# A change to a kernel

A Trainium2 kernel in raw Bass. Each change is traced through the code before it is run; then its result is given, and at the end why.

## The inputs

The reference program's inputs, by name, type and shape:

~~~text
x: float32 [32, 128, 128]
cond_1024: float32 [32, 128]
L0_cond_Wx: float32 [128, 512]
L0_cond_Wh: float32 [128, 512]
L0_cond_b: float32 [512]
L0_ffn_norm_weight: float32 [128]
L0_ffn_router_w: float32 [8, 128]
L0_ffn_sw1: float32 [128, 512]
L0_ffn_sb1: float32 [512]
L0_ffn_sw2: float32 [512, 128]
L0_ffn_sb2: float32 [128]
L0_ffn_ew1: float32 [8, 128, 512]
L0_ffn_eb1: float32 [8, 512]
L0_ffn_ew2: float32 [8, 512, 128]
L0_ffn_eb2: float32 [8, 128]
~~~

## The kernel

This version passes the check below. Parts that the changes do not touch are left out, as marked.

~~~python
import concourse.bass as bass
from concourse import mybir
from contextlib import ExitStack
F32 = mybir.dt.float32
F32R = mybir.dt.float32r
I32 = mybir.dt.int32
BF16 = mybir.dt.bfloat16
F16 = mybir.dt.float16
ALU = mybir.AluOpType
ACT = mybir.ActivationFunctionType
AX = mybir.AxisListType
N = 32
T = 128
D = 128
HID = 512
E = 8
X = E + 1
KT = HID // 128
GATES = 4
GS = 128 // N
# ... lines 21 to 27 stand in the diff
ZB = 3
OPEN = LAG + 1
OPEN_WEIGHT = 1
WRING = 5
RING = 6
H_SCALE = 2.0 ** 12
WH_SCALE = 2.0 ** 14
WH_LEAST = 2.0 ** -40
EPS_RMS = 1e-8
EPS_TOP = 1e-6
ROW_B1 = 0
ROW_B2 = ROW_B1 + TILES
# ... lines 40 to 45 stand in the diff
class Segment:
    def __init__(self, ffn, lstm, base, start=LEAD, lead=LEAD, last=False, has_final=True):
# ... lines 48 to 59 stand in the diff
        for l in self.steps:
            if self.transposes_x(l):
                self.spare.append("x_next")
            if l == self.stats_at:
# ... lines 64 to 66 left out
            if l == start + 1 and ffn is not None:
                self.spare.append("comb")
            if l == start + 3 and has_final:
                self.spare.append("final")
    def tiles_at(self, l):
# ... lines 72 to 78 stand in the diff
    def held_back(self, l):
        return [j for j in self.first_layer(l)[-1:] if j < TILES - 1]
    def beside(self, l):
        return self.held_back(l - 1) + ([2] if self.ffn is not None and l == self.start else [])
    def taken_on(self, l):
        opened = range(3, OPEN) if self.ffn is not None and l == self.start else []
        return [*opened, *(j for j in self.first_layer(l) if j not in self.held_back(l))]
    def weighed_at(self, l):
        return [j // KT - 1 for j in self.tiles_at(l) if j >= KT and j % KT == 0]
# ... lines 88 to 107 stand in the diff
        def sb(name, shape, dt=F32):
            return ctx.enter_context(nc.sbuf_tensor(name, shape, dt))
# ... lines 110 to 113 left out
        x_chunk = sb("x_chunk", [128, GS, D])
        x_t = sb("x_t", [D, TOK])
        x_res = sb("x_res", [128, GS, D])
        out_sb = sb("out_sb", [128, GS, D])
# ... lines 118 to 130 left out
        hs = sb("hs", [128, (STEPS + LEAD) * N])
# ... lines 132 to 139 left out
        nw_scaled = sb("nw_scaled", [128, 1])
        rw_scaled = sb("rw_scaled", [128, E])
        ident, ones = sb("ident", [128, 128]), sb("ones", [128, 1])
        before = sb("before", [128, E, E])
        minus_half = sb("minus_half", [128, NG])
        stats = sb("stats", [128, NG, 1 + 3 * E])
        raw_logits = sb("raw_logits", [128, NG, E])
        var, rms = sb("var", [128, NG]), sb("rms", [128, NG])
        logits, probs = sb("logits", [128, NG, E]), sb("probs", [128, NG, E])
        above, equal = sb("above", [128, NG, E, E]), sb("equal", [128, NG, E, E])
# ... lines 150 to 158 stand in the diff
        w_hi = sb("w_hi", [128, X, 2, HID], F32R)
        w_lo = sb("w_lo", [128, X, 2, HID], F32R)
        h_full = [sb(f"h_full{s}", [128, TOK]) for s in range(RING)]
        h_hi = [sb(f"h_hi{s}", [128, TOK], F32R) for s in range(RING)]
        h_lo = [sb(f"h_lo{s}", [128, TOK], F32R) for s in range(RING)]
        weighted = [sb(f"weighted{s}", [128, TOK]) for s in range(2)]
        acc = sb("acc", [128, TOK])
        summed = sb("summed", [128, TOK])
        gate_ps = [ps(f"gate_ps{s}") for s in range(2)]
        z_ps = [ps(f"z_ps{s}") for s in range(ZB)]
        eo_ps = [ps(f"eo_ps{s}") for s in range(2)]
        spare_ps = ps("spare_ps")
# ... lines 171 to 174 left out
        s_w = [sem(f"w_dma{x_}") for x_ in range(X)]
        s_x = sem("x_chunk_dma")
        s_given_in = sem("given_dma")
        s_res = sem("x_res_dma")
        s_out = sem("out_dma")
# ... lines 180 to 184 left out
        s_bias = sem("bias_in_bank")
# ... lines 186 to 189 left out
        s_spare = sem("spare_written")
        s_spare_read = sem("spare_read")
# ... lines 192 to 201 left out
        s_w_hi = sem("w_hi_done")
        s_w_split = sem("w_split_done")
        s_z = sem("z_done")
        s_hf = sem("h_full_done")
        s_hi = sem("h_hi_done")
        s_lo = sem("h_lo_done")
        s_l2 = sem("h_used")
        s_wt = sem("weighted_done")
        s_acc = sem("acc_done")
        s_sq = sem("h_sq_done")
        s_copied = sem("lead_copied")
        s_raw = sem("raw_logits_done")
        s_var = sem("var_done")
        s_rms = sem("rms_done")
        s_logits = sem("logits_done")
        s_probs = sem("probs_done")
        s_route = sem("route_step")
        s_xhi = sem("xn_hi_done")
        s_xlo = sem("xn_lo_done")
        s_comb = sem("comb_done")
        s_total = sem("total_done")
        s_norm = sem("comb_step")
        s_masked = sem("ties_masked")
# ... lines 225 to 231 stand in the diff
        PARAM_STEPS = 7
        block = ctx.enter_context(nc.Block())
# ... lines 234 to 269 stand in the diff
            sp.dma_start(given[0:N, :], cond).then_inc(s_given_in, 16)
            sp.dma_start(given[N:, :], b.rearrange("(g p) -> g p", p=128)).then_inc(s_given_in, 16)
            load_x(0)
            for r, src in rows:
                sp.dma_start(params_in[r:r + src.shape[0], :], src).then_inc(s_params_in, 16)
            def load_expert(n):
                w1, w2 = (sw1, sw2) if n == 0 else (ew1[n - 1], ew2[n - 1])
                sp.dma_start(w_raw[n % WRING][:, 0, :], w1).then_inc(s_w[n], 16)
                sp.dma_start(w_raw[n % WRING][:, 1, :].rearrange("p (j o) -> p j o", j=KT),
                             w2.rearrange("(j p) o -> p j o", p=128)).then_inc(s_w[n], 16)
            for n in range(WRING):
                load_expert(n)
            def segment(g):
                if not g.tail and not g.last:
                    sp.wait_ge(s_spare, g.use("x_first") + 1 if g.first else g.base)
                    load_x(g.lstm + 1)
# ... lines 286 to 305 stand in the diff
            sp.wait_ge(s_spare_read, FINAL_USE + 1)
            store(CHUNKS - 1)
            sp.wait_ge(s_out, 16 * CHUNKS)
        @block.gpsimd
        def _(pool):
# ... lines 311 to 323 left out
            ordered(nc.gpsimd.affine_select(out=before[:, :, :], in_=before[:, :, :], compare_op=ALU.is_gt,
                                            fill=0.0, base=0, pattern=[[1, E], [-1, E]], channel_multiplier=0))
            nc.gpsimd.memset(minus_half[:, :], -0.5).then_inc(s_consts, 1)
            pool.wait_ge(s_consts, 3)
            def segment(g):
# ... lines 329 to 364 stand in the diff
            act.dma_start(wh_raw[:, :], Wh).then_inc(s_wh_in, 16)
# ... lines 366 to 378 stand in the diff
            nc.scalar.mul(wx[:, 0:S], wx_raw[:, 0:S], unit[:, UNIT_WX_HALF:UNIT_WX_HALF + 1])
            nc.scalar.mul(wx[:, S:], wx_raw[:, S:], unit[:, UNIT_WX:UNIT_WX + 1]).then_inc(s_wx, 1)
# ... lines 381 to 383 left out
            def squares(g, k):
                act.wait_ge(s_hs, g.step(GS * (k + 1)))
                if k == 0 and not g.first:
                    act.wait_ge(s_copied, g.lstm)
# ... lines 388 to 400 stand in the diff
                        s = g.step(l)
                        act.wait_ge(s_gates, s + 1)
# ... lines 403 to 410 stand in the diff
                        relu(g.ffn, j)
                    if g.opens(l) and not g.first:
                        relu(g.lstm, 0)
# ... lines 414 to 430 stand in the diff
            run(act, segment)
        @block.vector
        def _(dve):
# ... lines 434 to 443 left out
            nc.vector.tensor_reduce(row_max[:, :], wh_raw[:, :], AX.X, ALU.max, apply_absolute_value=True).then_inc(s_row_max, 1)
# ... lines 445 to 450 left out
            for column, factor in ((UNIT_WH, WH_SCALE), (UNIT_WH_HALF, WH_SCALE / 2), (UNIT_WX, WH_SCALE * H_SCALE),
                                   (UNIT_WX_HALF, WH_SCALE * H_SCALE / 2)):
                nc.vector.tensor_scalar(unit[:, column:column + 1], wh_top_inv[:, :], factor, None, ALU.mult).then_inc(s_unit, 1)
            nc.vector.tensor_scalar(unit[:, UNIT_TANH:UNIT_TANH + 1], wh_top[:, :], 1.0 / (WH_SCALE * H_SCALE), None, ALU.mult).then_inc(s_unit, 1)
# ... lines 455 to 457 left out
            nc.vector.tensor_scalar(b_cols[:, GATES - 1:], eo_ps[1][:, N + GATES - 1:N + GATES], unit[:, UNIT_WX:UNIT_WX + 1], None, ALU.mult).then_inc(s_bcols, 1)
# ... lines 459 to 462 left out
            nc.vector.tensor_scalar(h_init[:, :], eo_ps[1][:, 0:N], H_SCALE, None, ALU.mult).then_inc(s_given, 1)
            dve.wait_ge(s_wh, 1)
            wh_step(nc.vector.tensor_copy(wh_parts[:, 0, :], wh[:, :]))
            nc.vector.tensor_tensor(wh_parts[:, 1, :], wh[:, :], wh_parts[:, 0, :], ALU.subtract).then_inc(s_wh, 1)
            def prepare_params(l):
                if l == 1:
                    dve.wait_ge(s_spare, intro.use("params") + 1)
                    nc.vector.tensor_copy(params[:, :], spare_ps[:, 0:ROWS]).then_inc(s_spare_read, 1)
                    dve.wait_ge(s_spare_read, intro.use("params") + 1)
# ... lines 472 to 478 left out
                if l == 4:
                    param_step(nc.vector.tensor_tensor(rw_rest[:, 1, :], rw_rest[:, 0, :], rw_parts[:, 1, :], ALU.subtract))
# ... lines 481 to 542 stand in the diff
                        take_spare(g, l)
                    if g.has_step(l):
# ... lines 545 to 549 left out
                        nc.vector.scalar_tensor_tensor(uv[:, :, :], now[:, 0:2, :], 1.0, now[:, 3:5, :], ALU.add, ALU.mult).then_inc(s_uv, 1)
                        dve.wait_ge(s_uv, s + 1)
                        nc.vector.scalar_tensor_tensor(nxt[:, GATES, :], uv[:, 1, :], 0.5, uv[:, 0, :], ALU.mult, ALU.add).then_inc(s_c, 1)
                        nc.vector.tensor_scalar(o_scaled[:, :], now[:, 2, :], 1.0, H_SCALE / 2, ALU.add, ALU.mult).then_inc(s_o, 1)
# ... lines 554 to 562 left out
                    if g.has_step(l):
                        dve.wait_ge(s_tanh_c, s + 1)
                        dve.wait_ge(s_o, s + 1)
                        cols = slice(l * N, (l + 1) * N)
                        nc.vector.tensor_tensor(h_a[:, cols], o_scaled[:, :], tanh_c[:, :], ALU.mult).then_inc(s_ha, 1)
                        nc.vector.tensor_tensor(hs[:, cols], o_scaled[:, :], tanh_c[:, :], ALU.mult).then_inc(s_hs, 1)
                        dve.wait_ge(s_hs, s + 1)
                        nc.vector.tensor_tensor(h_b[:, cols], hs[:, cols], h_a[:, cols], ALU.subtract).then_inc(s_h, 1)
                    if g.first:
                        take_spare(g, l)
                    if l == g.start + 3 and g.has_final:
# ... lines 574 to 596 stand in the diff
                    for n in g.weighed_at(l):
                        weigh(g.ffn, n)
                    if g.opens(l):
                        for j in range(0 if g.first else 1, 2):
                            split(g.lstm, j)
# ... lines 602 to 608 stand in the diff
            def to_spare(g_use):
                wait(pe, s_spare_read, g_use)
# ... lines 611 to 624 stand in the diff
                bank = gate_ps[(l // GS) % 2]
                if g.first and l == 0:
                    pe.wait_ge(s_wh, 1)
                    pe.wait_ge(s_given, 1)
                    for k in range(GATES):
                        c0 = k * 128
                        last = nc.tensor.matmul(bank[:, c0:c0 + N], wh[:, k * D:(k + 1) * D], h_init[:, :], start=False, stop=False,
                                                skip_group_check=True)
                    last.then_inc(s_gates, 1)
# ... lines 634 to 637 left out
                cols = slice(prev * N, (prev + 1) * N)
                wait(pe, s_ha, s)
                for h, parts in ((h_a, (0, 1)), (h_b, (0,))):
                    for k in range(GATES):
                        c0 = k * 128 + (l % GS) * N
                        for w in parts:
                            if h is h_b and k == 0 and w == 0:
                                wait(pe, s_h, s)
                            last = nc.tensor.matmul(bank[:, c0:c0 + N], wh_parts[:, w, k * D:(k + 1) * D], h[:, cols], start=False,
# ... lines 647 to 684 stand in the diff
                    pe.wait_ge(s_consts, 1)
                    for bank in gate_ps:
                        last = nc.tensor.matmul(bank[:, :], opener[:, 0:128], opener[:, :], start=True, stop=True)
                    last.then_inc(s_opened, 1)
                    pe.wait_ge(s_consts, 2)
                    pe.wait_ge(s_row_max, 1)
                    nc.tensor.transpose(eo_ps[0][:, 0:128], row_max[:, 0:1].broadcast_to([128, 128]), ident[:, :]).then_inc(s_setup_ps, 1)
                    pe.wait_ge(s_given_in, 32)
                    nc.tensor.transpose(eo_ps[1][:, 0:N + GATES], given[:, :], ident[0:N + GATES, 0:N + GATES]).then_inc(s_setup_ps, 1)
                    transpose_x(0, g.use("x_first"))
# ... lines 695 to 701 stand in the diff
                    if g.first and l == 0:
                        pe.wait_ge(s_params_in, 6 * 16)
                        to_spare(g.use("params"))
                        nc.tensor.transpose(spare_ps[:, 0:ROWS], params_in[:, :], ident[0:ROWS, 0:ROWS]).then_inc(s_spare, 1)
# ... lines 706 to 716 stand in the diff
                        if OPEN <= j + LAG < TILES:
                            layer1(g.ffn, j + LAG)
                        layer2(g, j)
# ... lines 720 to 733 stand in the diff
                            nc.tensor.matmul(spare_ps[:, c0 + 1:c0 + 1 + 3 * E], h_a[:, cols], parts, start=True, stop=False)
                            last = nc.tensor.matmul(spare_ps[:, c0 + 1:c0 + 1 + 3 * E], h_b[:, cols], parts, start=False, stop=True)
                        last.then_inc(s_spare, 1)
# ... lines 737 to 743 stand in the diff
            run(pe, segment)
            final(CHUNKS - 1, FINAL_USE)
# ... lines 746 to 765 left out
~~~

## The check

Each version is built for the chip and then run in the instruction-level simulator with its race detector on. The run must end, and the outputs must be finite and agree with the reference within bounds. A version can fail by a data race, a semaphore race, a deadlock, NaN or inf, wrong values, a read of memory that it has not written, or a refusal by the build. The simulator fills memory that was never written with NaN and refuses most reads of bytes that still belong to an earlier tile.

## Change 1, to the kernel above

~~~diff
--- before.py
+++ after.py
@@ -21,7 +21,7 @@
 STEPS = 16
 TOK = STEPS * N
 NG = STEPS // GS
-CHUNKS = T // STEPS
+CHUNKS = T // STEPS + 1
 TILES = X * KT
 LEAD = 4
 LAG = 3
@@ -40,6 +40,16 @@
 ROW_NW = ROW_B2 + X
 ROW_RW = ROW_NW + 1
 ROWS = ROW_RW + E
+def steps_in(c):
+    return STEPS // 2 if isinstance(c, int) and c in (0, CHUNKS - 1) else STEPS
+def tokens(c):
+    return steps_in(c) * N
+def groups(c):
+    return steps_in(c) // GS
+def first_step(c):
+    return 0 if isinstance(c, int) and c == 0 else c * STEPS - STEPS // 2
+def first_group(c):
+    return 0 if isinstance(c, int) and c == 0 else c * NG - NG // 2
 def wait(eng, sem, value):
     if not isinstance(value, int) or value > 0:
         eng.wait_ge(sem, value)
@@ -48,12 +58,16 @@
         self.ffn, self.lstm, self.base = ffn, lstm, base
         self.first, self.last, self.tail = ffn is None, last, lstm is None
         self.has_final = has_final
-        self.start, self.end = start, STEPS + lead
-        self.before = STEPS + start
+        self.size = STEPS if lstm is None else steps_in(lstm)
+        self.start, self.end = start, self.size + lead
+        self.before = (steps_in(ffn) if ffn is not None else 0) + start
         self.steps = range(start, self.end)
-        self.stats_at, self.scale_at = (None, None) if self.tail else (STEPS, STEPS + 1)
+        self.stats_at, self.scale_at = (None, None) if self.tail else (self.size, self.size + 1)
         later = 0 if self.first else 1
-        self.take_stats_at, self.take_scale_at = (None, None) if self.tail else (STEPS + later, STEPS + 1 + later)
+        self.take_stats_at, self.take_scale_at = (None, None) if self.tail else (self.size + later, self.size + 1 + later)
+        self.split_xn_at = None if self.tail else self.size + 1 if self.first else self.end - 2
+        self.copy_at = start + 1 if start < LEAD or self.size < STEPS else 2 * GS
+        self.squares_at = [STEPS - 6, STEPS - 4, STEPS - 2, STEPS] if self.size == STEPS else [self.size - 2, self.size]
         self.spare = []
         if self.first:
             self.spare += ["x_first", "params"]
@@ -72,7 +86,8 @@
         if self.ffn is None or l < self.start:
             return range(0)
         work = [j + sum(OPEN <= k + LAG < TILES for k in range(j)) for j in range(TILES)]
-        per_step = (2 * TILES - OPEN + OPEN_WEIGHT) / (self.end - self.start)
+        n = self.end - self.start
+        per_step = max((2 * TILES - OPEN + OPEN_WEIGHT) / n, (work[TILES - LAG - 1] + 1) / (n - 1))
         return [j for j in range(TILES) if int(work[j] / per_step) == l - self.start]
     def first_layer(self, l):
         return [j + LAG for j in self.tiles_at(l) if OPEN <= j + LAG < TILES]
@@ -88,20 +103,20 @@
     def opens(self, l):
         return not self.tail and l == self.end - 1
     def has_step(self, l):
-        return not self.tail and not (self.last and l >= STEPS)
+        return not self.tail and not (self.last and l >= self.size)
     def transposes_x(self, l):
-        return not self.tail and not self.last and l == STEPS - GS
+        return not self.tail and not self.last and l == self.size - GS
     def starts_gates(self, l):
-        return not self.tail and l % GS == 1 and not (self.last and l // GS + 1 >= NG)
+        return not self.tail and l % GS == 1 and not (self.last and l // GS + 1 >= self.size // GS)
     def primes(self, l):
         k = l // GS + 1
-        if self.tail or (self.last and k >= NG) or l % GS not in (2, 3):
+        if self.tail or (self.last and k >= self.size // GS) or l % GS not in (2, 3):
             return None
         return k, range(0, 2) if l % GS == 2 else range(2, GATES)
     def use(self, name):
         return self.base + self.spare.index(name)
     def step(self, l):
-        return self.lstm * STEPS + l
+        return first_step(self.lstm) + l
 def adaln_ffn_kernel(nc, x, cond, Wx, Wh, b, nw, rw, sw1, sb1, sw2, sb2, ew1, eb1, ew2, eb2, out):
     ctx = ExitStack()
     with ctx:
@@ -150,9 +165,9 @@
         rank, chosen = sb("rank", [128, NG, E]), sb("chosen", [128, NG, E])
         total_eps, eps_top, minus_one = (sb(name, [128, NG]) for name in ("total_eps", "eps_top", "minus_one"))
         total, total_inv = sb("total", [128, NG]), sb("total_inv", [128, NG])
-        comb = sb("comb", [128, E, NG])
+        comb = sb("comb", [128, E * NG])
         comb_rows = sb("comb_rows", [E * NG, 128])
-        comb_bc = sb("comb_bc", [128, E, TOK])
+        comb_bc = sb("comb_bc", [128, E * TOK])
         xn = sb("xn", [128, TOK])
         xn_hi, xn_lo = sb("xn_hi", [128, TOK], F32R), sb("xn_lo", [128, TOK], F32R)
         w_raw = [sb(f"w_raw{x_}", [128, 2, HID]) for x_ in range(WRING)]
@@ -225,7 +240,6 @@
         s_row = sem("comb_rows_dma")
         s_bc = [sem(f"comb_bc_dma{s}") for s in range(2)]
         ROUTE = 4
-        SQUARES_AT = [STEPS - 6, STEPS - 4, STEPS - 2, STEPS]
         UNITS = 9
         UNIT_WH, UNIT_WH_HALF, UNIT_WX, UNIT_WX_HALF, UNIT_TANH = range(5)
         WH_STEPS = 3
@@ -234,36 +248,43 @@
         FIRST_LEAD = 2
         intro = Segment(None, 0, 0, start=0, lead=FIRST_LEAD, has_final=False)
         early = Segment(0, 1, len(intro.spare), start=FIRST_LEAD, has_final=False)
-        loop_base = early.base + len(early.spare)
-        loop_uses = len(Segment(1, 2, 0).spare)
-        LOOP_END = CHUNKS - 2
+        second = Segment(1, 2, early.base + len(early.spare))
+        loop_base = second.base + len(second.spare)
+        loop_uses = len(second.spare)
+        LOOP_START, LOOP_END = 2, CHUNKS - 3
         def looped(i):
-            return Segment(i, i + 1, (i - 1) * loop_uses + loop_base)
-        late = Segment(CHUNKS - 2, CHUNKS - 1, loop_base + (LOOP_END - 1) * loop_uses, last=True)
+            return Segment(i, i + 1, (i - LOOP_START) * loop_uses + loop_base)
+        peeled = Segment(LOOP_END, LOOP_END + 1, loop_base + (LOOP_END - LOOP_START) * loop_uses)
+        late = Segment(CHUNKS - 2, CHUNKS - 1, peeled.base + len(peeled.spare), lead=STEPS + LEAD - steps_in(CHUNKS - 1), last=True)
         outro = Segment(CHUNKS - 1, None, late.base + len(late.spare))
         FINAL_USE = outro.base + len(outro.spare)
         def run(eng, segment):
             segment(intro)
             segment(early)
-            with eng.Fori(1, LOOP_END) as i:
+            segment(second)
+            with eng.Fori(LOOP_START, LOOP_END) as i:
                 segment(looped(i))
+            segment(peeled)
             segment(late)
             segment(outro)
         comb_dram = nc.dram_tensor("comb_scratch", (CHUNKS, E * TOK), F32, kind="Internal").ap()
-        def by_step(tile):
-            return tile[:, :].rearrange("p (g t n) -> p g t n", g=NG, t=GS)
-        def by_group(tile):
-            return tile[:, :].rearrange("p (t n g) -> p g t n", t=GS, n=N)
-        x_by_chunk = x.rearrange("n (c g t) d -> c n g (t d)", g=NG, t=GS)
-        out_by_chunk = out.rearrange("n (c g t) d -> c n g (t d)", g=NG, t=GS)
+        def by_step(tile, c):
+            return tile[:, 0:tokens(c)].rearrange("p (g t n) -> p g t n", t=GS, n=N)
+        def by_group(tile, c):
+            return tile[:, 0:tokens(c)].rearrange("p (t n g) -> p g t n", t=GS, n=N)
+        def chunk_of(a, c):
+            if steps_in(c) < STEPS:
+                return a[:, first_step(c):first_step(c) + steps_in(c), :].rearrange("n (g t) d -> n g (t d)", t=GS)
+            whole = a[:, STEPS // 2:T - STEPS // 2, :].rearrange("n (c g t) d -> c n g (t d)", g=NG, t=GS)
+            return whole[c - 1]
         @block.sync
         def _(sp):
             def load_x(c):
-                sp.dma_start(x_chunk[:, :, :].rearrange("p t d -> p (t d)"), x_by_chunk[c]).then_inc(s_x, 16)
+                sp.dma_start(x_chunk[0:N * groups(c), :, :].rearrange("p t d -> p (t d)"), chunk_of(x, c)).then_inc(s_x, 16)
             def load_residual(c):
-                sp.dma_start(x_res[:, :, :].rearrange("p t d -> p (t d)"), x_by_chunk[c]).then_inc(s_res, 16)
+                sp.dma_start(x_res[0:N * groups(c), :, :].rearrange("p t d -> p (t d)"), chunk_of(x, c)).then_inc(s_res, 16)
             def store(c):
-                sp.dma_start(out_by_chunk[c], out_sb[:, :, :].rearrange("p t d -> p (t d)")).then_inc(s_out, 16)
+                sp.dma_start(chunk_of(out, c), out_sb[0:N * groups(c), :, :].rearrange("p t d -> p (t d)")).then_inc(s_out, 16)
             rows = [(ROW_B1, sb1.rearrange("(j p) -> j p", p=128)), (ROW_B1 + KT, eb1.rearrange("e (j p) -> (e j) p", p=128)),
                     (ROW_B2, sb2.rearrange("(a p) -> a p", a=1)), (ROW_B2 + 1, eb2),
                     (ROW_NW, nw.rearrange("(a p) -> a p", a=1)), (ROW_RW, rw)]
@@ -286,20 +307,21 @@
                 for l in g.steps:
                     if l == g.start + 1 and g.ffn is not None:
                         sp.wait_ge(s_spare_read, g.use("comb") + 1)
-                        sp.dma_start(comb_dram[g.ffn].rearrange("(r t) -> r t", t=128), comb_rows[:, :]).then_inc(s_row, 16)
+                        rows, half_width = E * groups(g.ffn), E // 2 * tokens(g.ffn)
+                        sp.dma_start(comb_dram[g.ffn, 0:rows * 128].rearrange("(r t) -> r t", t=128), comb_rows[0:rows, :]).then_inc(s_row, 16)
                         sp.wait_ge(s_row, (g.ffn + 1) * 16)
                         for half in range(2):
                             wait(sp, s_wt, g.ffn * X - (0 if half else E // 2))
-                            sp.dma_start(comb_bc[:, half * E // 2:(half + 1) * E // 2, :].rearrange("p e t -> p (e t)"),
-                                         comb_dram[g.ffn, half * E // 2 * TOK:(half + 1) * E // 2 * TOK].partition_broadcast(128)
+                            part = slice(half * half_width, (half + 1) * half_width)
+                            sp.dma_start(comb_bc[:, part], comb_dram[g.ffn, part].partition_broadcast(128)
                                          ).then_inc(s_bc[half], 16)
                     if l == g.start + 3 and g.ffn is not None:
                         if g.has_final:
                             sp.wait_ge(s_spare_read, g.use("final") + 1)
                             store(g.ffn - 1)
                         load_residual(g.ffn)
-                    n = WRING + l // 2 - 1
-                    if g.first and l % 2 == 0 and WRING <= n < X:
+                    n = WRING + l
+                    if g.first and n < X:
                         sp.wait_ge(s_w_split, 2 * (n - WRING + 1))
                         load_expert(n)
             run(sp, segment)
@@ -329,36 +351,40 @@
                 for l in g.steps:
                     if l == g.take_stats_at:
                         pool.wait_ge(s_var, g.lstm + 1)
-                        nc.gpsimd.tensor_tensor(rms[:, :], var[:, :], minus_half[:, :], ALU.pow).then_inc(s_rms, 1)
+                        ng = groups(g.lstm)
+                        nc.gpsimd.tensor_tensor(rms[:, 0:ng], var[:, 0:ng], minus_half[:, 0:ng], ALU.pow).then_inc(s_rms, 1)
                         pool.wait_ge(s_rms, g.lstm + 1)
                         pool.wait_ge(s_raw, g.lstm + 1)
-                        nc.gpsimd.tensor_tensor(logits[:, :, :], raw_logits[:, :, :],
-                                                rms[:, :].unsqueeze(2).broadcast_to([128, NG, E]), ALU.mult).then_inc(s_logits, 1)
+                        nc.gpsimd.tensor_tensor(logits[:, 0:ng, :], raw_logits[:, 0:ng, :],
+                                                rms[:, 0:ng].unsqueeze(2).broadcast_to([128, ng, E]), ALU.mult).then_inc(s_logits, 1)
                     if l == g.start and g.ffn is not None:
                         pool.wait_ge(s_total, g.ffn + 1)
-                        nc.gpsimd.tensor_tensor(total_eps[:, :], total[:, :], eps_top[:, :], ALU.add).then_inc(s_norm, 1)
+                        ng = groups(g.ffn)
+                        nc.gpsimd.tensor_tensor(total_eps[:, 0:ng], total[:, 0:ng], eps_top[:, 0:ng], ALU.add).then_inc(s_norm, 1)
                         pool.wait_ge(s_norm, g.ffn * 2 + 1)
-                        nc.gpsimd.tensor_tensor(total_inv[:, :], total_eps[:, :], minus_one[:, :], ALU.pow).then_inc(s_norm, 1)
+                        nc.gpsimd.tensor_tensor(total_inv[:, 0:ng], total_eps[:, 0:ng], minus_one[:, 0:ng], ALU.pow).then_inc(s_norm, 1)
                         pool.wait_ge(s_norm, g.ffn * 2 + 2)
-                        nc.gpsimd.tensor_tensor(comb[:, :, :].rearrange("p e g -> p g e"), chosen[:, :, :],
-                                                total_inv[:, :].unsqueeze(2).broadcast_to([128, NG, E]), ALU.mult).then_inc(s_comb, 1)
+                        nc.gpsimd.tensor_tensor(comb[:, 0:E * ng].rearrange("p (e g) -> p g e", e=E), chosen[:, 0:ng, :],
+                                                total_inv[:, 0:ng].unsqueeze(2).broadcast_to([128, ng, E]), ALU.mult).then_inc(s_comb, 1)
                     for n in g.weighed_at(l):
                         if n > 0:
                             pool.wait_ge(s_wt, g.ffn * X + n + 1)
                             wait(pool, s_acc, g.ffn * E + n - 1)
-                            nc.gpsimd.tensor_tensor(acc[:, :], acc[:, :], weighted[n % 2][:, :], ALU.add).then_inc(s_acc, 1)
+                            width = tokens(g.ffn)
+                            nc.gpsimd.tensor_tensor(acc[:, 0:width], acc[:, 0:width], weighted[n % 2][:, 0:width], ALU.add).then_inc(s_acc, 1)
                     if g.opens(l):
                         pool.wait_ge(s_route, g.lstm * ROUTE + 2)
-                        nc.gpsimd.tensor_tensor(equal[:, :, :, :], equal[:, :, :, :],
-                                                before[:, :, :].unsqueeze(1).broadcast_to([128, NG, E, E]), ALU.mult).then_inc(s_masked, 1)
+                        ng = groups(g.lstm)
+                        nc.gpsimd.tensor_tensor(equal[:, 0:ng, :, :], equal[:, 0:ng, :, :],
+                                                before[:, :, :].unsqueeze(1).broadcast_to([128, ng, E, E]), ALU.mult).then_inc(s_masked, 1)
                         pool.wait_ge(s_masked, g.lstm * 2 + 1)
-                        nc.gpsimd.tensor_tensor(above[:, :, :, :], above[:, :, :, :], equal[:, :, :, :], ALU.add).then_inc(s_masked, 1)
+                        nc.gpsimd.tensor_tensor(above[:, 0:ng, :, :], above[:, 0:ng, :, :], equal[:, 0:ng, :, :], ALU.add).then_inc(s_masked, 1)
                     if l == g.end - 1 and g.ffn is not None and not g.tail:
                         pool.wait_ge(s_wt, (g.ffn + 1) * X)
                         pool.wait_ge(s_acc, (g.ffn + 1) * E - 1)
                         if g.has_final:
                             pool.wait_ge(s_spare, g.use("final") + 1)
-                        nc.gpsimd.tensor_tensor(by_group(summed), by_step(acc), by_step(weighted[(X - 1) % 2]), ALU.add).then_inc(s_acc, 1)
+                        nc.gpsimd.tensor_tensor(by_group(summed, g.ffn), by_step(acc, g.ffn), by_step(weighted[(X - 1) % 2], g.ffn), ALU.add).then_inc(s_acc, 1)
             run(pool, segment)
         @block.scalar
         def _(act):
@@ -366,13 +392,13 @@
             act.dma_start(wx_raw[:, :], Wx).then_inc(s_wx_in, 16)
             act.wait_ge(s_consts, 2)
             nc.scalar.mul(gates[0][:, GATES, :], ident[:, 0:N], 0.0).then_inc(s_zero_c, 1)
-            def evacuate_x(use):
+            def evacuate_x(c, use):
                 act.wait_ge(s_spare, use + 1)
-                nc.scalar.copy(by_step(x_t), by_group(spare_ps)).then_inc(s_spare_read, 1)
+                nc.scalar.copy(by_step(x_t, c), by_group(spare_ps, c)).then_inc(s_spare_read, 1)
             def start_gates(group):
                 nc.scalar.copy(gate_ps[group % 2][:, :].rearrange("p (g c) -> p g c", g=GATES),
                                b_cols[:, :].unsqueeze(2).broadcast_to([128, GATES, 128])).then_inc(s_bias, 1)
-            evacuate_x(intro.use("x_first"))
+            evacuate_x(0, intro.use("x_first"))
             act.wait_ge(s_wx_in, 16)
             act.wait_ge(s_unit, UNITS)
             S = (GATES - 1) * D
@@ -388,13 +414,13 @@
                 cols = slice(k * 128, (k + 1) * 128)
                 nc.scalar.activation(h_sq[:, cols], hs[:, cols], ACT.Square).then_inc(s_sq, 1)
             def relu(c, j):
-                J = c * TILES + j
+                J, width = c * TILES + j, tokens(c)
                 act.wait_ge(s_z, J + 1)
                 wait(act, s_l2, J - RING + 1)
                 bias = params[:, ROW_B1 + j:ROW_B1 + j + 1]
                 if j % 2 == 0:
-                    nc.scalar.activation(h_hi[j % RING][:, :], z_ps[j % ZB][:, :], ACT.Relu, bias=bias)
-                nc.scalar.activation(h_full[j % RING][:, :], z_ps[j % ZB][:, :], ACT.Relu, bias=bias).then_inc(s_hf, 1)
+                    nc.scalar.activation(h_hi[j % RING][:, 0:width], z_ps[j % ZB][:, 0:width], ACT.Relu, bias=bias)
+                nc.scalar.activation(h_full[j % RING][:, 0:width], z_ps[j % ZB][:, 0:width], ACT.Relu, bias=bias).then_inc(s_hf, 1)
             def segment(g):
                 for l in g.steps:
                     if g.has_step(l):
@@ -403,8 +429,8 @@
                         nc.scalar.activation(gates[l % 2][:, 0:GATES, :],
                                              gate_ps[(l // GS) % 2][:, :].rearrange("p (g t n) -> p g t n", g=GATES, n=N)[:, :, l % GS, :],
                                              ACT.Tanh, scale=unit[:, UNIT_TANH:UNIT_TANH + 1]).then_inc(s_gates_act, 1)
-                    if not g.tail and l in SQUARES_AT:
-                        squares(g, SQUARES_AT.index(l))
+                    if not g.tail and l in g.squares_at:
+                        squares(g, g.squares_at.index(l))
                     if g.starts_gates(l):
                         start_gates(l // GS + 1)
                     for j in g.beside(l):
@@ -414,17 +440,17 @@
                     if g.has_step(l):
                         act.wait_ge(s_c, s + 1)
                         nc.scalar.activation(tanh_c[:, :], gates[(l + 1) % 2][:, GATES, :], ACT.Tanh, scale=0.5).then_inc(s_tanh_c, 1)
-                    if g.first and l < 2 * X:
-                        n, w = l // 2, l % 2
-                        act.wait_ge(s_w[n], 32)
-                        nc.scalar.copy(w_hi[:, n, w, :], w_raw[n % WRING][:, w, :]).then_inc(s_w_hi, 1)
+                    if g.first and l < X:
+                        act.wait_ge(s_w[l], 32)
+                        for w in range(2):
+                            nc.scalar.copy(w_hi[:, l, w, :], w_raw[l % WRING][:, w, :]).then_inc(s_w_hi, 1)
                     if g.transposes_x(l):
-                        evacuate_x(g.use("x_next"))
+                        evacuate_x(g.lstm + 1, g.use("x_next"))
                     for j in g.taken_on(l):
                         relu(g.ffn, j)
                     if l == g.scale_at:
                         act.wait_ge(s_logits, g.lstm + 1)
-                        nc.scalar.activation(probs[:, :, :], logits[:, :, :], ACT.Sigmoid).then_inc(s_probs, 1)
+                        nc.scalar.activation(probs[:, 0:groups(g.lstm), :], logits[:, 0:groups(g.lstm), :], ACT.Sigmoid).then_inc(s_probs, 1)
                     if g.opens(l):
                         for j in range(0 if g.first else 1, 2):
                             relu(g.lstm, j)
@@ -481,62 +507,69 @@
                     last = param_step(nc.vector.tensor_copy(rw_parts[:, 2, :], rw_rest[:, 1, :]))
                     assert last == PARAM_STEPS
             def split(c, j):
-                J = c * TILES + j
+                J, width = c * TILES + j, tokens(c)
                 dve.wait_ge(s_hf, J + 1)
                 if j % 2:
-                    nc.vector.tensor_copy(h_hi[j % RING][:, :], h_full[j % RING][:, :]).then_inc(s_hi, 1)
+                    nc.vector.tensor_copy(h_hi[j % RING][:, 0:width], h_full[j % RING][:, 0:width]).then_inc(s_hi, 1)
                     dve.wait_ge(s_hi, c * (TILES // 2) + j // 2 + 1)
-                nc.vector.tensor_tensor(h_lo[j % RING][:, :], h_full[j % RING][:, :],
-                                        h_hi[j % RING][:, :].bitcast(F32), ALU.subtract).then_inc(s_lo, 1)
+                nc.vector.tensor_tensor(h_lo[j % RING][:, 0:width], h_full[j % RING][:, 0:width],
+                                        h_hi[j % RING][:, 0:width].bitcast(F32), ALU.subtract).then_inc(s_lo, 1)
             def weigh(c, n):
                 dve.wait_ge(s_l2, c * TILES + (n + 1) * KT)
+                width = tokens(c)
                 b2 = params[:, ROW_B2 + n:ROW_B2 + n + 1]
                 if n == 0:
                     wait(dve, s_acc, c * E)
-                    nc.vector.tensor_scalar(acc[:, :], eo_ps[0][:, :], b2, None, ALU.add).then_inc(s_wt, 1)
+                    nc.vector.tensor_scalar(acc[:, 0:width], eo_ps[0][:, 0:width], b2, None, ALU.add).then_inc(s_wt, 1)
                 else:
                     dve.wait_ge(s_bc[(n - 1) // (E // 2)], (c + 1) * 16)
                     wait(dve, s_acc, c * E + n - 2)
-                    nc.vector.scalar_tensor_tensor(weighted[n % 2][:, :], eo_ps[n % 2][:, :], b2, comb_bc[:, n - 1, :],
+                    nc.vector.scalar_tensor_tensor(weighted[n % 2][:, 0:width], eo_ps[n % 2][:, 0:width], b2,
+                                                   comb_bc[:, (n - 1) * width:n * width],
                                                    ALU.add, ALU.mult).then_inc(s_wt, 1)
             def final(ffn, use):
                 dve.wait_ge(s_spare, use + 1)
                 dve.wait_ge(s_res, 16 * (ffn + 1))
                 wait(dve, s_out, 16 * ffn)
-                nc.vector.tensor_tensor(out_sb[:, :, :], spare_ps[:, :].rearrange("p (t d) -> p t d", t=GS),
-                                        x_res[:, :, :], ALU.add).then_inc(s_spare_read, 1)
+                rows = N * groups(ffn)
+                nc.vector.tensor_tensor(out_sb[0:rows, :, :], spare_ps[0:rows, :].rearrange("p (t d) -> p t d", t=GS),
+                                        x_res[0:rows, :, :], ALU.add).then_inc(s_spare_read, 1)
             def split_xn(g):
                 c = g.lstm
                 dve.wait_ge(s_spare_read, g.use("scale") + 1)
                 wait(dve, s_z, c * TILES)
-                nc.vector.tensor_copy(xn_hi[:, :], xn[:, :]).then_inc(s_xhi, 1)
+                nc.vector.tensor_copy(xn_hi[:, 0:tokens(c)], xn[:, 0:tokens(c)]).then_inc(s_xhi, 1)
                 dve.wait_ge(s_xhi, c + 1)
-                nc.vector.tensor_tensor(xn_lo[:, :], xn[:, :], xn_hi[:, :].bitcast(F32), ALU.subtract).then_inc(s_xlo, 1)
+                nc.vector.tensor_tensor(xn_lo[:, 0:tokens(c)], xn[:, 0:tokens(c)], xn_hi[:, 0:tokens(c)].bitcast(F32), ALU.subtract).then_inc(s_xlo, 1)
             def compare(c):
                 dve.wait_ge(s_probs, c + 1)
-                other = probs[:, :, :].unsqueeze(2).broadcast_to([128, NG, E, E])
-                own = probs[:, :, :].unsqueeze(3).broadcast_to([128, NG, E, E])
-                nc.vector.tensor_tensor(above[:, :, :, :], other, own, ALU.is_gt).then_inc(s_route, 1)
-                nc.vector.tensor_tensor(equal[:, :, :, :], other, own, ALU.is_equal).then_inc(s_route, 1)
+                ng = groups(c)
+                other = probs[:, 0:ng, :].unsqueeze(2).broadcast_to([128, ng, E, E])
+                own = probs[:, 0:ng, :].unsqueeze(3).broadcast_to([128, ng, E, E])
+                nc.vector.tensor_tensor(above[:, 0:ng, :, :], other, own, ALU.is_gt).then_inc(s_route, 1)
+                nc.vector.tensor_tensor(equal[:, 0:ng, :, :], other, own, ALU.is_equal).then_inc(s_route, 1)
             def rank_probs(c):
                 dve.wait_ge(s_masked, (c + 1) * 2)
-                nc.vector.tensor_reduce(rank[:, :, :], above[:, :, :, :], AX.X, ALU.add).then_inc(s_route, 1)
+                nc.vector.tensor_reduce(rank[:, 0:groups(c), :], above[:, 0:groups(c), :, :], AX.X, ALU.add).then_inc(s_route, 1)
             def choose(c):
                 dve.wait_ge(s_route, c * ROUTE + 3)
-                nc.vector.scalar_tensor_tensor(chosen[:, :, :], rank[:, :, :], 1.5, probs[:, :, :], ALU.is_lt, ALU.mult).then_inc(s_route, 1)
+                ng = groups(c)
+                nc.vector.scalar_tensor_tensor(chosen[:, 0:ng, :], rank[:, 0:ng, :], 1.5, probs[:, 0:ng, :], ALU.is_lt, ALU.mult).then_inc(s_route, 1)
                 dve.wait_ge(s_route, (c + 1) * ROUTE)
-                nc.vector.tensor_reduce(total[:, :], chosen[:, :, :], AX.X, ALU.add).then_inc(s_total, 1)
+                nc.vector.tensor_reduce(total[:, 0:ng], chosen[:, 0:ng, :], AX.X, ALU.add).then_inc(s_total, 1)
             def take_spare(g, l):
                 if l == g.take_stats_at:
                     dve.wait_ge(s_spare, g.use("stats") + 1)
-                    nc.vector.tensor_copy(stats[:, :, :], spare_ps[:, 0:NG * (1 + 3 * E)].rearrange("p (g k) -> p g k", g=NG)).then_inc(s_spare_read, 1)
+                    ng = groups(g.lstm)
+                    nc.vector.tensor_copy(stats[:, 0:ng, :], spare_ps[:, 0:ng * (1 + 3 * E)].rearrange("p (g k) -> p g k", g=ng)).then_inc(s_spare_read, 1)
                     dve.wait_ge(s_spare_read, g.use("stats") + 1)
-                    nc.vector.tensor_scalar(var[:, :], stats[:, :, 0], 1.0 / (D * H_SCALE * H_SCALE), EPS_RMS, ALU.mult, ALU.add).then_inc(s_var, 1)
-                    nc.vector.tensor_reduce(raw_logits[:, :, :], stats[:, :, 1:].rearrange("p g (k e) -> p g e k", k=3),
+                    nc.vector.tensor_scalar(var[:, 0:ng], stats[:, 0:ng, 0], 1.0 / (D * H_SCALE * H_SCALE), EPS_RMS, ALU.mult, ALU.add).then_inc(s_var, 1)
+                    nc.vector.tensor_reduce(raw_logits[:, 0:ng, :], stats[:, 0:ng, 1:].rearrange("p g (k e) -> p g e k", k=3),
                                             AX.X, ALU.add).then_inc(s_raw, 1)
                 if l == g.take_scale_at:
                     dve.wait_ge(s_spare, g.use("scale") + 1)
-                    nc.vector.scalar_tensor_tensor(xn[:, :], hs[:, 0:TOK], nw_scaled[:, 0:1], spare_ps[:, :], ALU.mult, ALU.mult).then_inc(s_spare_read, 1)
+                    width = tokens(g.lstm)
+                    nc.vector.scalar_tensor_tensor(xn[:, 0:width], hs[:, 0:width], nw_scaled[:, 0:1], spare_ps[:, 0:width], ALU.mult, ALU.mult).then_inc(s_spare_read, 1)
             def segment(g):
                 for l in g.steps:
                     if not g.first:
@@ -574,23 +607,24 @@
                         final(g.ffn - 1, g.use("final"))
                     if g.first:
                         prepare_params(l)
-                    if g.first and l < 2 * X:
-                        n, w = l // 2, l % 2
-                        dve.wait_ge(s_w_hi, l + 1)
-                        nc.vector.tensor_tensor(w_lo[:, n, w, :], w_raw[n % WRING][:, w, :], w_hi[:, n, w, :].bitcast(F32), ALU.subtract).then_inc(s_w_split, 1)
+                    if g.first and l < X:
+                        for w in range(2):
+                            dve.wait_ge(s_w_hi, 2 * l + w + 1)
+                            nc.vector.tensor_tensor(w_lo[:, l, w, :], w_raw[l % WRING][:, w, :], w_hi[:, l, w, :].bitcast(F32), ALU.subtract).then_inc(s_w_split, 1)
                     if l == g.start + 1 and g.ffn is not None:
                         dve.wait_ge(s_spare, g.use("comb") + 1)
-                        nc.vector.tensor_copy(comb_rows[:, :], spare_ps[0:E * NG, 0:128]).then_inc(s_spare_read, 1)
+                        rows = E * groups(g.ffn)
+                        nc.vector.tensor_copy(comb_rows[0:rows, :], spare_ps[0:rows, 0:128]).then_inc(s_spare_read, 1)
                     for j in g.taken_on(l):
                         split(g.ffn, j)
-                    if l == g.take_scale_at:
+                    if l == g.split_xn_at:
                         split_xn(g)
                         if g.first:
                             compare(g.lstm)
-                    if l == 2 * GS and not g.first and not g.tail:
+                    if l == g.copy_at and not g.first and not g.tail:
                         dve.wait_ge(s_h, g.step(l))
                         for state in (h_a, h_b, hs):
-                            last = nc.vector.tensor_copy(state[:, 0:g.start * N], state[:, TOK:TOK + g.start * N])
+                            last = nc.vector.tensor_copy(state[:, 0:g.start * N], state[:, tokens(g.ffn):tokens(g.ffn) + g.start * N])
                         last.then_inc(s_copied, 1)
                     if l == g.start and g.ffn is not None:
                         choose(g.ffn)
@@ -602,7 +636,8 @@
             run(dve, segment)
             dve.wait_ge(s_acc, CHUNKS * E - 1)
             dve.wait_ge(s_wt, CHUNKS * X)
-            nc.vector.tensor_tensor(by_group(summed), by_step(acc), by_step(weighted[(X - 1) % 2]), ALU.add).then_inc(s_acc, 1)
+            nc.vector.tensor_tensor(by_group(summed, CHUNKS - 1), by_step(acc, CHUNKS - 1),
+                                    by_step(weighted[(X - 1) % 2], CHUNKS - 1), ALU.add).then_inc(s_acc, 1)
             final(CHUNKS - 1, FINAL_USE)
         @block.tensor
         def _(pe):
@@ -611,14 +646,15 @@
             def transpose_x(c, use):
                 pe.wait_ge(s_x, 16 * (c + 1))
                 to_spare(use)
+                rows = N * groups(c)
                 for t in range(GS):
-                    last = nc.tensor.transpose(spare_ps[:, t * 128:(t + 1) * 128], x_chunk[:, t, :], ident[:, :])
+                    last = nc.tensor.transpose(spare_ps[:, t * rows:(t + 1) * rows], x_chunk[0:rows, t, :], ident[0:rows, 0:rows])
                 last.then_inc(s_spare, 1)
-            def prime(group, which):
+            def prime(group, place, which):
                 bank = gate_ps[group % 2]
                 for k in which:
                     nc.tensor.matmul(bank[:, k * 128:(k + 1) * 128], wx[:, k * D:(k + 1) * D],
-                                     x_t[:, (group % NG) * 128:(group % NG + 1) * 128], start=False, stop=False,
+                                     x_t[:, place * 128:(place + 1) * 128], start=False, stop=False,
                                      skip_group_check=True)
             def lstm_step(g, l):
                 s = g.step(l)
@@ -647,38 +683,39 @@
                                                     stop=(l % GS == GS - 1), skip_group_check=True)
                 last.then_inc(s_gates, 1)
             def layer1(c, j):
-                J = c * TILES + j
+                J, width = c * TILES + j, tokens(c)
                 n, k = j // KT, j % KT
                 if j == 0:
                     pe.wait_ge(s_xlo, c + 1)
                 wait(pe, s_hf, J - ZB + 1)
                 if isinstance(c, int) and c == 0 and k == 0:
                     pe.wait_ge(s_w_split, 2 * n + 1)
-                z, cols = z_ps[j % ZB][:, :], slice(k * 128, (k + 1) * 128)
-                nc.tensor.matmul(z, w_hi[:, n, 0, cols], xn_hi[:, :], start=True, stop=False)
-                nc.tensor.matmul(z, w_lo[:, n, 0, cols], xn_hi[:, :], start=False, stop=False)
-                nc.tensor.matmul(z, w_hi[:, n, 0, cols], xn_lo[:, :], start=False, stop=True).then_inc(s_z, 1)
+                z, cols = z_ps[j % ZB][:, 0:width], slice(k * 128, (k + 1) * 128)
+                nc.tensor.matmul(z, w_hi[:, n, 0, cols], xn_hi[:, 0:width], start=True, stop=False)
+                nc.tensor.matmul(z, w_lo[:, n, 0, cols], xn_hi[:, 0:width], start=False, stop=False)
+                nc.tensor.matmul(z, w_hi[:, n, 0, cols], xn_lo[:, 0:width], start=False, stop=True).then_inc(s_z, 1)
             def layer2(g, j):
-                J = g.ffn * TILES + j
+                J, width = g.ffn * TILES + j, tokens(g.ffn)
                 n, k = j // KT, j % KT
                 pe.wait_ge(s_lo, J + 1)
                 if k == 0:
                     wait(pe, s_wt, g.ffn * X + (n - 1 if n else 0))
                 if isinstance(g.ffn, int) and g.ffn == 0 and k == 0:
                     pe.wait_ge(s_w_split, 2 * n + 2)
-                eo, cols = eo_ps[n % 2][:, :], slice(k * 128, (k + 1) * 128)
-                nc.tensor.matmul(eo, w_hi[:, n, 1, cols], h_hi[j % RING][:, :], start=(k == 0), stop=False)
-                nc.tensor.matmul(eo, w_lo[:, n, 1, cols], h_hi[j % RING][:, :], start=False, stop=False)
-                nc.tensor.matmul(eo, w_hi[:, n, 1, cols], h_lo[j % RING][:, :], start=False, stop=(k == KT - 1)).then_inc(s_l2, 1)
-            def broadcast_columns(src):
-                for k in range(NG):
+                eo, cols = eo_ps[n % 2][:, 0:width], slice(k * 128, (k + 1) * 128)
+                nc.tensor.matmul(eo, w_hi[:, n, 1, cols], h_hi[j % RING][:, 0:width], start=(k == 0), stop=False)
+                nc.tensor.matmul(eo, w_lo[:, n, 1, cols], h_hi[j % RING][:, 0:width], start=False, stop=False)
+                nc.tensor.matmul(eo, w_hi[:, n, 1, cols], h_lo[j % RING][:, 0:width], start=False, stop=(k == KT - 1)).then_inc(s_l2, 1)
+            def broadcast_columns(src, n):
+                for k in range(n):
                     last = nc.tensor.transpose(spare_ps[:, k * 128:(k + 1) * 128], src(k).broadcast_to([128, 128]), ident[:, :])
                 last.then_inc(s_spare, 1)
             def final(ffn, use):
                 pe.wait_ge(s_acc, E * (ffn + 1))
                 to_spare(use)
+                rows = N * groups(ffn)
                 for k in range(GS):
-                    last = nc.tensor.transpose(spare_ps[:, k * 128:(k + 1) * 128], summed[:, k * 128:(k + 1) * 128], ident[:, :])
+                    last = nc.tensor.transpose(spare_ps[0:rows, k * 128:(k + 1) * 128], summed[:, k * rows:(k + 1) * rows], ident[:, :])
                 last.then_inc(s_spare, 1)
             def segment(g):
                 if g.first:
@@ -695,7 +732,7 @@
                     pe.wait_ge(s_wx, 1)
                     pe.wait_ge(s_bias, 1)
                     wait(pe, s_spare_read, g.use("x_first") + 1)
-                    prime(0, range(GATES))
+                    prime(0, 0, range(GATES))
                 for l in g.steps:
                     if g.has_step(l):
                         lstm_step(g, l)
@@ -706,11 +743,12 @@
                     if g.transposes_x(l):
                         transpose_x(g.lstm + 1, g.use("x_next"))
                     if g.primes(l):
-                        if l == STEPS - GS + 2:
+                        if l == g.size - GS + 2:
                             wait(pe, s_spare_read, g.use("x_next") + 1)
                         if l % GS == 2:
-                            pe.wait_ge(s_bias, g.lstm * NG + l // GS + 2)
-                        prime(*g.primes(l))
+                            pe.wait_ge(s_bias, first_group(g.lstm) + l // GS + 2)
+                        k, which = g.primes(l)
+                        prime(k, k if k < groups(g.lstm) else k - groups(g.lstm), which)
                     if l == g.start + 3 and g.has_final:
                         final(g.ffn - 1, g.use("final"))
                     for j in g.tiles_at(l):
@@ -720,14 +758,14 @@
                     if l == g.start + 1 and g.ffn is not None:
                         pe.wait_ge(s_comb, g.ffn + 1)
                         to_spare(g.use("comb"))
-                        nc.tensor.transpose(spare_ps[0:E * NG, 0:128], comb[:, :, :].rearrange("p e g -> p (e g)"), ident[:, :]).then_inc(s_spare, 1)
+                        nc.tensor.transpose(spare_ps[0:E * groups(g.ffn), 0:128], comb[:, 0:E * groups(g.ffn)], ident[:, :]).then_inc(s_spare, 1)
                     if l == g.stats_at:
-                        pe.wait_ge(s_sq, NG * (g.lstm + 1))
+                        pe.wait_ge(s_sq, first_group(g.lstm) + groups(g.lstm))
                         if g.first:
                             pe.wait_ge(s_consts, 3)
                             pe.wait_ge(s_params, PARAM_STEPS)
                         to_spare(g.use("stats"))
-                        for q in range(NG):
+                        for q in range(groups(g.lstm)):
                             cols, c0 = slice(q * 128, (q + 1) * 128), q * (1 + 3 * E)
                             nc.tensor.matmul(spare_ps[:, c0:c0 + 1], h_sq[:, cols], ones[:, :], start=True, stop=True)
                             parts = rw_parts[:, :, :].rearrange("p k e -> p (k e)")
@@ -737,7 +775,7 @@
                     if l == g.scale_at:
                         pe.wait_ge(s_rms, g.lstm + 1)
                         to_spare(g.use("scale"))
-                        broadcast_columns(lambda k: rms[:, k:k + 1])
+                        broadcast_columns(lambda k: rms[:, k:k + 1], groups(g.lstm))
                     if g.opens(l):
                         for j in range(OPEN):
                             layer1(g.lstm, j)
~~~

### Trace

1. Diff, in order.
   - CHUNKS goes 8 to 9. Helpers size chunks 0 and 8 at 8 steps, others at 16.
   - Segment gains size, `split_xn_at`, `copy_at` and `squares_at`; `per_step` gets a max; predicates use size; `step` uses `first_step`.
   - `comb` and `comb_bc` become flat.
   - Segments are now intro, early, second, loop, peeled, late (lead 12), outro.
   - DMAs of x, residual, output and comb are cut to size; expert loads, `w_hi` and `w_lo` go one expert per step.
   - Pool, ACT, DVE and PE operands are narrowed to `tokens` or `groups`; `prime` takes a place.

2. Coverage. `first_step` gives 0, 8, 24, ..., 104, 120. Intro runs l=0..9 (steps 0..9). Early runs l=2..19, `step` 8+l, so 10..27. Second starts at 24+4=28. Peeled (lstm 7) ends at 104+19=123. Late starts at 124 and `l >= self.size` stops it after 127. All 128 steps occur once. The loop previously ran `Fori(1, 6)` with late at 6, so the end is exclusive; now i=2..5 and peeled is 6.

3. Spare indices. Intro: x_first, params, x_next (4), stats (8), scale (9). Early: comb (3), x_next (12), stats (16), scale (17). Second, loop and peeled: comb 5, final 7, x_next 12, stats, scale, five uses each. Late: comb 5, final 7, stats 8, scale 9. Outro: comb, final. `peeled` base adds 4 trips times 5. Numbering matches PE issue order.

4. Gate banks and bias. Does an 8-step first chunk shift bank parity? Chunk c starts at group 4c-2, even, so local `l // GS` keeps parity. Bias counts: group 0 gives 1, l=1 gives 2, l=5 gives 3, l=9 gives 4. Early l=2 waits 2+0+2=4; l=6 waits 5, after its own start at l=5. Second l=6 waits 6+1+2=9, and early ends at 8. Peeled l=18 waits 26+4+2=32, and primes place 5-4=1 for late. Late needs no more priming, as `k >= 2` returns None. The counts agree.

5. `x_t` overwrite at intro l=4: chunk 1 replaces chunk 0's 256 columns. Group 1 was primed at l=2,3, before the transposes on PE, and the Trainium skill's tensor-engine page says matmuls complete in program order; `act.wait_ge(s_spare, use + 1)` therefore covers those reads. Group 2 primes at l=6, where `l == g.size - GS + 2` waits for the evacuation and place is 2-2=0.

6. Partial x: 64 rows, partition n*2+g. Transposes land at `t * rows`, 256 columns, and `by_group` reads (t n g) with g=2. Input [64,128] with a 64x64 identity is consistent. Output uses the reverse: `summed[:, k*rows...]` into `spare_ps[0:rows, ...]`, then 64 rows to the matching DRAM view. For a loop index, `whole[c - 1]` starts at step 8+16(c-1), which equals `first_step`; the loop never names chunk 0 or 8 (next x is at most 7, store at least 1).

7. Lead copy in early at l=3: source columns 256:320 (intro l=8,9), destination 0:64. At l=8 the source would be overwritten, so 3 precedes it. Who still reads 0:64? Stats matmuls and squares of chunk 0 finished before DVE passed `s_spare` for stats in intro; the scale multiply is DVE's own, and DVE waits for its `s_spare_read` in intro's `split_xn`. Late copies at l=5 from 512:640; squares start at l=6 and wait `s_copied` 8, the eighth copy. `s_copied` and `s_sq` (first_group 30 + 2 = 32) add up.

8. Late's stats at l=8 read `h_b` of step 7, but `s_sq` only follows `s_hs`, and `lstm_step(8)` does not exist to wait `s_h`. Is `h_b` unordered? `per_step` is max(69/16, 64/15) = 4.3125. tiles_at(8) is j=10,11; tiles_at(7) is 7,8,9, so taken_on(7) is 10,11. PE runs `layer2(11)` before stats, and that waits `s_lo` from `split(11)`, issued by DVE at l=7 after the `h_b` subtract. VectorE is strict FIFO, so this wait orders `h_b`.

9. Late's early scale. Stats are taken at 9 and `xn` is written at 10, while split waits to l=18. `xn` has only DVE readers. `xn_hi` is overwritten after `wait(dve, s_z, c * TILES)`; tile 35's first layer is issued with j=32, int(63/4.3125)=14, l=18. This is where it was before, and early also gives l=18 (63/3.833). DVE splits taken tiles before `split_xn`; weights needed by j<=31 were issued at earlier steps or by held tiles. No new cycle appears.
   At l=9 PE's scale waits `s_rms`; Pool's first action there waits `s_var`, from DVE's first action there, which needs PE's l=8 stats. PE's l=8 tiles need only relus and splits from l<=7. ACT's l=8 begins with squares of a completed `hs`. The chain advances.

10. `comb_bc` with changing widths. Chunk 0 uses 0:1024 and 1024:2048; chunk 1's first half writes 0:2048. Its wait is only `s_wt >= 9-4 = 5`, so weights n=5..8 of chunk 0 could still read 1024:2048. Other ordering: the DMA follows `s_spare_read` of comb in second, which follows PE's wait on `s_comb`. Pool increments that after early's last step, where it waited `s_wt, (g.ffn + 1) * X` = 9. All chunk-0 reads are therefore complete. Chunk 7 to 8 only shrinks, and the same Pool wait gives 72.

11. Routing layout. `comb[:, 0:16]` is e*2+g; its transpose gives 16 rows, stored as r*128+t. Expert e is 256 contiguous values, matching `(n - 1) * width`. `half_width` 4*256 agrees. The `rows` assigned inside SP's `segment` is local, so the parameter list is unaffected.

12. Experts. SP at l=0..3 loads n=5..8 after `s_w_split >= 2(l+1)`, freeing slot l. ACT at l waits `s_w[l]` 32; DVE waits `2l+w+1`. Nine experts finish by l=8, before intro ends at 9. Expert 5's load needs only the split of step 0. Parameters finish at l=4, before stats wait for 7 at l=8.

13. Reads beyond narrowed writes. `relu`, `split`, both layers, `weigh`, accumulation and `summed` all take the same width; `relu(g.lstm, j)` in late uses 256 for chunk 8, as outro does. Stats read 2*25 columns for short chunks, and scale reads 256 columns from two broadcasts. `rms`, `var`, `probs`, `rank`, `chosen` and `total` use `groups(c)` throughout. No unwritten byte is reached in the printed lines.

14. Totals: `s_acc` gains 8 per chunk, so final waits 72 and the closing add waits 71; `s_out` waits 144 with nine stores. The lines for `prev` and the non-first `compare` are left out; `before` is 10 for early and 20 otherwise, matching the last written column.

15. No fault survived. The riskiest new access is chunk 1's wide `comb_bc` DMA over chunk 0's second half, closed by Pool's `pool.wait_ge(s_wt, (g.ffn + 1) * X)` before `s_comb`; next is late's `h_b` read, closed by `pe.wait_ge(s_lo, J + 1)`. The forecast is a pass, with residual risk in the unprinted lines.

Verdict before the run: it passes the check (chance of passing: 84 in 100).

### Result

The version passed the check.

## Why change 1 passed

A near version deadlocked:

~~~text
DeadlockException: Deadlock detected!
simulate(): machine quiescent with 21 timeline(s) still parked — deadlock:
  core 0 I-1638: parked on SemWait { wait: SyncWait { sync_type: semaphore, id: 130, ant_name: Some("gates_summed"), wait_mode: sem_ge_imm, wait_value: Some(127), wait_reg: None }, receive_overhead_ns: 8 }
  core 0 I-183: parked on SemWait { wait: SyncWait { sync_type: semaphore, id: 129, ant_name: Some("spare_read"), wait_mode: sem_ge_imm, wait_value: Some(40), wait_reg: None }, receive_overhead_ns: 0 }
[cut]
~~~

From that version to this one:

~~~diff
--- before.py
+++ after.py
@@ -66,4 +66,5 @@
         later = 0 if self.first else 1
         self.take_stats_at, self.take_scale_at = (None, None) if self.tail else (self.size + later, self.size + 1 + later)
+        self.split_xn_at = None if self.tail else self.size + 1 if self.first else self.end - 2
         self.copy_at = start + 1 if start < LEAD or self.size < STEPS else 2 * GS
         self.squares_at = [STEPS - 6, STEPS - 4, STEPS - 2, STEPS] if self.size == STEPS else [self.size - 2, self.size]
@@ -255,5 +256,5 @@
             return Segment(i, i + 1, (i - LOOP_START) * loop_uses + loop_base)
         peeled = Segment(LOOP_END, LOOP_END + 1, loop_base + (LOOP_END - LOOP_START) * loop_uses)
-        late = Segment(CHUNKS - 2, CHUNKS - 1, peeled.base + len(peeled.spare), last=True)
+        late = Segment(CHUNKS - 2, CHUNKS - 1, peeled.base + len(peeled.spare), lead=STEPS + LEAD - steps_in(CHUNKS - 1), last=True)
         outro = Segment(CHUNKS - 1, None, late.base + len(late.spare))
         FINAL_USE = outro.base + len(outro.spare)
@@ -617,5 +618,5 @@
                     for j in g.taken_on(l):
                         split(g.ffn, j)
-                    if l == g.take_scale_at:
+                    if l == g.split_xn_at:
                         split_xn(g)
                         if g.first:
~~~

The risk is the step `g.start + 1` of `late`. DVE there waits for the comb transpose before `for j in g.taken_on(l)`, and PE issues that transpose after the step's tiles. So no tile of the step may need a split taken in the same step.

The near version gave `late` the default lead: steps 4 to 11, `per_step` = max(69/8, 64/7) = 9.14. Step 5 gets tiles 6 to 9. Tile 6 issues `layer1` of tile 9 and tile 9 runs `layer2`, whose `pe.wait_ge(s_lo, J + 1)` needs `split` of 9. DVE reaches that only after `comb_rows`, which waits for PE: a cycle.

The message names no cycle, but fits. Comb is use 39, so SP's `g.use("comb") + 1` is 40, the parked `spare_read` wait. `gates_summed` at 127 is likely ACT's step 126, `l` = 6 of `late`, which PE never reached.

`lead=STEPS + LEAD - steps_in(CHUNKS - 1)` gives lead 12, 16 steps and 4.3125. Step 5 then holds tiles 3 and 4, both taken at step 4. The longer segment also needs `split_xn_at` = 18: `take_scale_at` is 10, where `wait(dve, s_z, c * TILES)` would want 288 while the last first layer is issued at 18 (that mix was not run). The ordering rule comes from the code.

On a chip. No chip run of this version is shown, and a pass in the simulator leaves that open.

The trace in hindsight. Steps 8 and 9 came nearest to it, with 4.3125 units of `work` per step and the last first layer at `l` = 18, where `split_xn` now sits. The outcome was right, but the near version's cycle was not examined: step 9's "No new cycle appears" checks steps 8, 9 and 18 and never the comb transpose at step 5, although the claim holds.

Step 14 is false in "10 for early and 20 otherwise": `before` is 0 for `intro` and 8 + 4 = 12 for `outro`, though neither short value is seen used in the printed lines. Its `prev` remark, and step 4's "Group 0 gives 1", rest on left-out lines; the pass settles these doubts for the simulator only.

To carry over. When a segment's step count shrinks while it must still issue all 36 tiles, recompute which tiles fall on the step where an engine waits for another's late transpose, and check that none needs a split issued after that wait.
